# A change to a kernel

A Trainium2 kernel in raw Bass. Each change is traced through the code before it is run; then its result is given, and at the end why.

## The inputs

From the reference program:

~~~python
kernel_name = 'mk_conv_attn_hybrid_d2_conv_nchw128_r2_6cfd5d'
~~~

The reference program's inputs, by name, type and shape:

~~~text
x: float32 [2, 64, 32, 32]
L0_conv_Wq: float32 [64, 64]
L0_conv_bq: float32 [64]
L0_conv_Wk: float32 [64, 64]
L0_conv_bk: float32 [64]
L0_conv_Wv: float32 [64, 64]
L0_conv_bv: float32 [64]
L0_conv_Wo: float32 [64, 64]
L0_conv_bo: float32 [64]
L0_conv_gn_w: float32 [64]
L0_conv_gn_b: float32 [64]
L1_attn_v_matrix: float32 [4, 8, 1, 64, 64]
L1_attn_q_matrix: float32 [4, 8, 1, 64, 64]
L1_ffn_router_w: float32 [64, 8]
L1_ffn_router_b: float32 [8]
L1_ffn_expert_w: float32 [8, 64, 64]
L1_ffn_expert_b: float32 [8, 64]
~~~

## The kernel

This version passes the check below. Parts that the changes do not touch are left out, as marked.

~~~python
from contextlib import ExitStack
from concourse import mybir
ALU = mybir.AluOpType
ACT = mybir.ActivationFunctionType
AX_X = mybir.AxisListType.X
AX_XY = mybir.AxisListType.XY
AX_XYZ = mybir.AxisListType.XYZ
F32 = mybir.dt.float32
F32R = mybir.dt.float32r
BF16 = mybir.dt.bfloat16
U32 = mybir.dt.uint32
P = 128
B = 2
C = 64
N = 1024
H = 8
DH = C // H
NH = 512
HALVES = N // NH
TT = N // P
QB = 256
QT = QB // P
PP = H // 2
BLOCKS = [(b, pp, qh) for b in range(B) for pp in range(PP) for qh in range(HALVES)]
UNITS = TT * len(BLOCKS)
HT = NH // P
VW = 32
VU = 16
V_COLS = VW + VU
LAYERS = 4
NHEAD = 8
E = 8
SCALE = float(DH) ** -0.5
EPS = 1e-5
PARTS = 3
HG = 4
MAX_ROW = 96
SPLIT = 2
OPERAND_LOADS = 10
COMBOS = SPLIT * SPLIT
HEAD_AT = 64
TOP_ROW = COMBOS * DH
HALF_ROWS = 64
SCORE_ROWS = TOP_ROW + SPLIT
CHUNKS = (("q", 0), ("k", 0), ("k", 1), ("q", 1))
BY_POOL_CHUNK = 3
CHUNK_BANKS = (4, 5, 6, 7)
SECOND_BANK = 2
WARM_COLS = 256
SMALL_BANK = 3
FIRST_IDLE = 30
TOGETHER = 2
RUNS = UNITS // TOGETHER
RUNS_OF = TT // TOGETHER
PAIRS_OF = 2 * TOGETHER
PHASE = 3
VALUES_LAG = 4
MAX_BANKS = 4
ROWS_AHEAD = 3
LEAD = TT + 2
CATCH_UP = (0, 1)
V_TILES = {2: (0, 1), 5: (1, 3), 6: (3, 5), 7: (5, 7), 8: (7, 8)}
FILL = 8
DIRECT = 2
NORM_LAG = 3
NORM_GROUPS = ((0, 6), (6, 12))
NORM_AFTER = 5
LAST = len(BLOCKS) - 1
OUT_GROUPS = [(blk, blk + 1) for blk in range(0, LAST - 1, 2)] + [(LAST - 1,), (LAST,)]
OUT_OF = {blk: o for o, blks in enumerate(OUT_GROUPS) for blk in blks}
LAST_OUT = len(OUT_GROUPS) - 1
LATE = LAST_OUT - 2
LATE_BLOCKS = OUT_GROUPS[LATE][0]
ATTN_T_BANKS = (6, 0, 4)
ST_BANKS = (4, 5, 6)
WIDE_BANKS = (0, 4, 2)
WIDE_SMALL = 6
PV_BANK = 7
P_RING = 8
IN_REST = 10
IN_GATES = 12
PROJ_BANKS = (1, 3, 2)
QUARTER = N // P // 4
LN1_ORDER = (2, 3, 0, 1)
PIECES = ((0, 4), (4, 6), (6, 8))
ZT_BANK = 6
YT_BANKS = (0, 1, 2, 3)
GT_BANKS = (4, 5)
GB_BANKS = (0, 1, 2, 3, 4, 5)
MOE_BANKS = (6, 7)
OUT_PIECES = ((0, NH), (NH, NH + QB), (NH + QB, N))
MOE = [(c, b, k) for c in range(2) for k in range(E // 2) for b in range(B)]
BY_POOL = [i for i in range(B, len(MOE) - B) if i % 3 == 2]
BY_DVE = [i for i in range(len(MOE)) if i not in BY_POOL]
SCALED = 6
def conv_attn_hybrid_kernel(nc, x, wqk, sel, wv, wo, cols, bv_row, vt, q_pairs, router, expw, expb, rb_row, consts, cbf, ones, out):
    with ExitStack() as ctx:
        def sb(name, shape, dt=F32):
            return ctx.enter_context(nc.sbuf_tensor(name, shape, dt))
        def sem(name):
            return ctx.enter_context(nc.semaphore(name))
        parts_dram = nc.dram_tensor("parts_scratch", (B, SPLIT, P, N), F32, kind="Internal").ap()
        psum = ctx.enter_context(nc.psum_tensor("psum", [P, 8, 512], F32))
# ... lines 104 to 144 left out
        o_sb = sb("o_sb", [P, 2, QB])
        o_tok = sb("o_tok", [P, len(BLOCKS), HT * 2, DH + 1])
        rden = sb("rden", [P, len(BLOCKS), HT, 2])
        attn = sb("attn", [P, TT, B, C])
        spare_q = early
        y = spare_q[:, 0:2 * N].rearrange("p (t b u c) -> p t b u c", t=TT, b=B, u=2)
        yt2 = spare_q[:, 2 * N:4 * N].rearrange("p (b n) -> p b n", b=B)
        res = spare_q[:, 4 * N:5 * N]
        scaled = spare_q[:, 5 * N:5 * N + SCALED * NH].rearrange("p (i n) -> p i n", n=NH)
        spare = probs[:].rearrange("p u j n -> p (u j n)").rearrange("p (a n) -> p a n", n=N)
# ... lines 155 to 173 left out
        u_l = sb("u_l", [P, C])
        tt_l = sb("tt_l", [P, C])
        tt_f = sb("tt_f", [P, C])
        cen_rw = sb("cen_rw", [P, P + B * E])
        lg, lg2, cand, hot1, hot2, gates, gate_rest = (
            spare[:, 0, i * TT * B * E:(i + 1) * TT * B * E].rearrange("p (a e) -> p a e", e=E) for i in range(7))
        m1 = sb("m1", [P, TT * B])
        m2 = sb("m2", [P, TT * B])
        pick = sb("pick", [P, TT * B])
        dlt = sb("dlt", [P, TT * B])
        ed = sb("ed", [P, TT * B])
        gate1 = sb("gate1", [P, TT * B])
        gate_part = sb("gate_part", [P, TT, P], BF16)
        gate_t = spare[:, 5, 0:N // 2].bitcast(BF16)
        expb_part = sb("expb_part", [P, 3, P], BF16)
        expb_rest = sb("expb_rest", [P, P])
        names = (
            "warm w_rep_zero in_x0 in_x1 in_w in_cols in_eye in_wqk1 in_v in_c in_bv idle_ready eye_rep_ready k_units_ready tops_zero marks_ready w_rep_ready k_rep_ready rep_part_ready fill_ready padded in_fill "
            "eps_ready attn_t_by_act v_middle_zero share_ready halves_zero in_gates maxima_done small_full rep_cols_ready rep_full rep_act rep_dve rep_pool first_row_in ident_r_ready v_out parts0 parts0_in parts1 in_rest zeroed_v v_ready qk_full v_full "
            "slot_full slot_free st_full st_done rden_ready normed late_rows_full late_row_in late_t_full late_normed last_full last_normed attn_t_full attn_t_copied pv_done o_copied out_written pool_chain max_split "
            "dve_chain proj_full crw_full crw_ready mean_ready off_full mean_full neg_mean_ready off_sq_ready var_full centred off_avg_ready "
            "x_shifted t1_ready cen1_full sq1_ready z_ready gram0_full zt_full zt_ready gv_full gv_act gv_dve "
            "m_full w_ready u_full u_ready tt_full tt_ready gram_full gram_ready tt_n_full tt_n_ready tt_cen_full tt_cen_ready cen2_full sq2_ready "
            "y_ready yt_full yt_ready logits_read delta_ready exp2_ready gate_zeroed gate_split gt_full "
            "gt0_ready var_ready root_ready rstd_ready gt1_ready gb_full gb_copied scaled_dve scaled_pool moe_done out_done expb_split").split()
        S = {n: sem(n) for n in names}
        ops_in = [sem(f"ops_in{slot}") for slot in range(B * PP)]
        mrow_in = [sem(f"mrow_in{i}") for i in range(2)]
        parts_out = [sem(f"parts_out{b}") for b in range(B)]
        def max_jobs(g):
            start = LEAD + TOGETHER * (g + sum(e < g for e in CATCH_UP))
            return [v for v in range(start, start + TOGETHER * (1 + (g in CATCH_UP))) if v < UNITS]
        def rep_rows(tile, w, i):
            return tile[:, w, HEAD_AT * i:HEAD_AT * i + TOP_ROW].rearrange("p (r d) -> p r d", d=DH)
        def head_weights(w, i):
            return (wqk_sb[:, 0:1, :].rearrange("p o (d v) -> p o d v", d=DH)[:, :, :, w * H + i]
                    .broadcast_to([P, COMBOS, DH]))
        def head_units(w, i):
            return (ident.rearrange("p (o d v) -> p o d v", o=1, d=DH)[:, :, :, w * H + i]
                    .broadcast_to([P, COMBOS, DH]))
        def max_of(v):
            blk, k = divmod(v, TT)
            return blk, k // 2, 1 - k % 2
        def scores_of(g):
            a, b = TOGETHER * g, TOGETHER * g + 1
            return [(a, 0), (b, 0), (a, 1), (b, 1)] if max_jobs(g) else [(a, 0), (a, 1), (b, 0), (b, 1)]
        def ends_phase(p):
            return p % PHASE == PHASE - 1
        def phase_end_from(p):
            return p + (PHASE - 1 - p) % PHASE
        FIRST_WIDE = min(g for g in range(RUNS) if not max_jobs(g))
        WIDE_PAIR = PAIRS_OF * FIRST_WIDE
# ... lines 226 to 235 left out
        def rows_pair(blk):
            return phase_end_from(PAIRS_OF * (RUNS_OF * blk - ROWS_AHEAD) + PAIRS_OF - 1)
        def output_pair(o):
            return out_done_at[o] + 2 * PHASE
        SECOND_ROWS = phase_end_from(PAIRS_OF * len(CATCH_UP))
        def small_jobs(p):
            jobs = []
            if p == SECOND_ROWS:
                jobs.append(("max_r", 1, 0))
            jobs += [("out_t", o, 0) for o in out_done_at if o < LATE and output_pair(o) == p]
            jobs += [("max_t", blk, 0) for blk in range(DIRECT, LAST) if rows_pair(blk) == p]
            return jobs
        ST_JOBS = [("max_r", 0, 0)]
        for g in range(RUNS):
# ... lines 250 to 255 left out
            if g in CATCH_UP:
                ST_JOBS.append(("qk", CATCH_UP.index(g), 0))
        st_index = {job: q for q, job in enumerate(ST_JOBS)}
        first_wide = min(n for kind, n, _ in ST_JOBS if kind == "unit")
        wide_at = st_index["unit", first_wide, 0]
        def st_banks(q):
            kind, n, _ = ST_JOBS[q]
            if kind == "unit":
                bank = WIDE_BANKS[(n - first_wide) % len(WIDE_BANKS)]
                return (bank, bank + 1)
            return (ST_BANKS[q % len(ST_BANKS)],)
        def st_before(q):
            return max((p for p in range(q) if set(st_banks(p)) & set(st_banks(q))), default=-1)
# ... lines 269 to 272 left out
        def divided_at(blk):
            return [(first, end) for first, end in NORM_GROUPS if end - 1 + NORM_LAG == blk]
        def exp_of(u, h):
            return st_index["unit", u, 0] if u >= first_wide else st_index["scores", u, h]
        block = ctx.enter_context(nc.Block())
        @block.sync
        def _(sp):
# ... lines 280 to 286 left out
            def ones_rows(b):
                sp.wait_ge(S["fill_ready"], 1)
                sp.wait_ge(S["padded"], 2 * (b + 1))
                slots = slice(1, PP) if b == 0 else slice(PP, B * PP)
                for i in range(2):
                    at = HEAD_AT * i + TOP_ROW
                    sp.dma_start(kop[at:at + SPLIT, slots, :].rearrange("p a (c n) -> p (a c) n", n=NH).bitcast(F32),
                                 fill[:, 0:1, :].broadcast_to([SPLIT, HALVES * (slots.stop - slots.start), NH])
                                 ).then_inc(S["in_fill"], 16)
            def store_parts(b):
                sp.wait_ge(S[f"parts{b}"], HALVES)
                for s in range(SPLIT):
                    sp.dma_start(parts_dram[b, s, :, :], part[s][:, b, :]).then_inc(parts_out[b], 16)
            def operands(slot):
                b, pp = divmod(slot, PP)
                sp.wait_ge(parts_out[b], 16 * SPLIT)
                rows = parts_dram[b].rearrange("s (d v) n -> (s d) v n", d=DH)
                for i in range(2):
                    q, k = 2 * pp + i, H + 2 * pp + i
                    for op, v, at, first, size in ((qop, q, 0, 0, 2 * DH), (kop, k, 0, 0, 2 * DH),
                                                   (qop, q, 2 * DH, 0, 2 * DH), (kop, k, 2 * DH, DH, DH),
                                                   (kop, k, 3 * DH, 0, DH)):
                        to = HEAD_AT * i + at
                        sp.dma_start(op[to:to + size, slot, :].bitcast(F32),
                                     rows[first:first + size, v, :]).then_inc(ops_in[slot], 16)
            def max_rows(i):
                b, pp, qh = BLOCKS[i]
                sp.wait_ge(S["st_done"], st_index["max_t", i, 0] + 1)
                for h in range(2):
                    at = HEAD_AT * h + TOP_ROW
                    sp.dma_start(qop[at:at + SPLIT, b * PP + pp, qh * NH:(qh + 1) * NH].bitcast(F32),
                                 max_row[h * SPLIT * HT:(h + 1) * SPLIT * HT, i % 2, :]).then_inc(mrow_in[i % 2], 16)
# ... lines 319 to 332 left out
            operands(5)
            max_rows(6)
            operands(6)
            max_rows(7)
            operands(7)
            for at, source in ((weight_sb[:], consts[:, 6 * P:6 * P + E]), (cen_rw[:, 0:P], consts[:, P:2 * P]),
                               (rw_sb[:], router), (wo_sb[:], wo), (expw_sb[:], expw),
                               (rb_sb[:], rb_row),
                               (eye2_sb[:], consts[:, 6 * P + E:])):
                sp.dma_start(at, source).then_inc(S["in_rest"], 16)
            max_rows(8)
            sp.dma_start(vt_sb[:], vt).then_inc(S["in_rest"], 16)
            max_rows(9)
            sp.dma_start(q_pair[:], q_pairs).then_inc(S["in_rest"], 16)
            sp.wait_ge(S["halves_zero"], 2)
            for b in range(B):
                for part_ in range(3):
                    to, at = b * HALF_ROWS + part_ * E, (part_ * B + b) * E
                    sp.dma_start(expb_sb[to:to + E, :], expb[at:at + E, :]).then_inc(S["in_gates"], 16)
                    sp.dma_start(select[to:to + E, :, :],
                                 cbf[at:at + E, (1 + b * (E // 2)) * P:(1 + (b + 1) * (E // 2)) * P]
                                 .rearrange("p (k n) -> p k n", n=P)).then_inc(S["in_gates"], 16)
            for i in range(10, LAST):
                max_rows(i)
            for n, (first, end) in enumerate(OUT_PIECES):
                sp.wait_ge(S["out_done"], n + 1)
                sp.dma_start(out[:, first:end], res[:, first:end]).then_inc(S["out_written"], 16)
            sp.wait_ge(S["out_written"], 16 * len(OUT_PIECES))
        @block.tensor
        def _(pe):
            pe.wait_ge(S["idle_ready"], 1)
            for _ in range(FIRST_IDLE):
                nc.tensor.matmul(psum[:, ST_BANKS[0], 0:P], idle[:, 0:P], idle[:],
                                 start=True, stop=True, skip_group_check=True)
            def rep_constants():
                pe.wait_ge(S["eye_rep_ready"], 2)
                pe.wait_ge(S["k_units_ready"], 2)
                pe.wait_ge(S["in_cols"], 16)
                for w in range(2):
                    last = nc.tensor.matmul(psum[:, SMALL_BANK, w:w + 1], eye_rep[:, w, :], cols_sb[:, 0:1],
                                            start=True, stop=True, skip_group_check=True)
                last.then_inc(S["small_full"], 1)
            def replicated(i, bank, first, end):
                what, hf = CHUNKS[i]
                nc.tensor.matmul(psum[:, bank, 0:end - first], w_rep[:, int(what == "k"), :],
                                 x_sb[:, hf * NH + first:hf * NH + end], start=True, stop=True).then_inc(S["rep_full"], 1)
            pe.wait_ge(S["w_rep_ready"], 1)
            pe.wait_ge(S["in_x0"], 16)
            replicated(0, CHUNK_BANKS[0], 0, QB)
# ... lines 382 to 388 left out
            def queries_and_keys(b, hf, bank):
                return nc.tensor.matmul(psum[:, bank, :], wqk_sb[:, b, :], x_sb[:, hf * NH:(hf + 1) * NH],
                                        start=True, stop=True)
            def half_queries_and_keys(b, hf, c, bank):
                return nc.tensor.matmul(psum[:, bank, c * QB:(c + 1) * QB], wqk_sb[:, b, :],
                                        x_sb[:, hf * NH + c * QB:hf * NH + (c + 1) * QB], start=True, stop=True,
                                        skip_group_check=True)
            def v_tiles(first, end):
                for t in range(first, end):
                    last = nc.tensor.matmul(psum[:, 6 + t // 4, (t % 4) * P:(t % 4 + 1) * P], x_sb[:, t * P:(t + 1) * P],
                                            wv_sb[:], start=True, stop=True, skip_group_check=True)
                    if t % 4 == 3:
                        last.then_inc(S["v_full"], 1)
# ... lines 402 to 423 left out
            def st_free(job):
                q = st_index[job]
                if st_before(q) >= 0:
                    pe.wait_ge(S["st_done"], st_before(q) + 1)
                return st_banks(q)[0]
# ... lines 429 to 456 left out
            def rows_of_max(blk, bank):
                pe.wait_ge(S["max_split"], blk + 1)
                for t in range(HT):
                    last = nc.tensor.matmul(psum[:, bank, t * P:(t + 1) * P], max_wide[:, t, :], ident_r[:],
                                            start=True, stop=True, skip_group_check=True)
                return last
            def first_rows(blk):
                rows_of_max(blk, st_free(("max_r", blk, 0))).then_inc(S["st_full"], 1)
            def fill(n, bank, at, start):
                for _ in range(n):
                    nc.tensor.matmul(psum[:, bank, at:at + P], idle[:, 0:P], idle[:],
                                     start=start, stop=True, skip_group_check=True)
            def maxima_to_rows(blk):
                pe.wait_ge(S["max_split"], blk + 1)
                bank = st_free(("max_t", blk, 0))
                nc.tensor.transpose(psum[0:SPLIT * 2 * HT, bank, 0:P], max_part[:, blk % 2, :, :, :].rearrange("p h s t -> p (h s t)"),
                                    ident).then_inc(S["st_full"], 1)
            def output_to_tokens(o, bank):
                pe.wait_ge(S["o_copied"], o + 1)
                for q in range(QT):
                    last = nc.tensor.transpose(psum[:, bank, q * P:(q + 1) * P],
                                               o_sb[:, o % 2, q * P:(q + 1) * P], ident)
                return last
            def attn_to_channels(i):
                if i == 0:
                    pe.wait_ge(S["slot_free"], HALVES * UNITS)
                    pe.wait_ge(S["normed"], LATE_BLOCKS)
                    pe.wait_ge(S["late_normed"], LAST_OUT - LATE)
                else:
                    pe.wait_ge(S["last_normed"], 1)
                for q, tile in enumerate(range(*PIECES[i])):
                    last = nc.tensor.transpose(psum[:, ATTN_T_BANKS[i], q * P:(q + 1) * P], attn[:, tile, :, :], ident)
                last.then_inc(S["attn_t_full"], 1)
# ... lines 490 to 515 left out
            def values_until(n):
                while half_units[0] < n:
                    u, first = divmod(half_units[0], 2)
                    end = 2 if first or half_units[0] + 2 <= n else 1
                    values(u, first, end)
                    half_units[0] += end - first
            def small_work(p):
                for kind, n, _ in small_jobs(p):
                    if kind == "max_r":
                        first_rows(n)
                    elif kind == "max_t":
                        maxima_to_rows(n)
                    else:
                        output_to_tokens(n, st_free((kind, n, 0))).then_inc(S["st_full"], 1)
            def after_pair(p):
                if p == SECOND_ROWS:
                    small_work(p)
                if p in values_goal:
                    values_until(values_goal[p])
                if p != SECOND_ROWS:
                    small_work(p)
            def keep_warm(n, bank):
                for _ in range(n):
                    nc.tensor.matmul(psum[:, bank, 0:WARM_COLS], ident_bf, cbf_sb[:, 1:1 + WARM_COLS // P, :],
                                     start=True, stop=True, skip_group_check=True)
# ... lines 541 to 553 left out
            for v in range(LEAD):
# ... lines 555 to 563 left out
                elif v == 6:
                    pe.wait_ge(S["rep_act"], len(CHUNKS) + 1)
                if v in V_TILES:
                    v_tiles(*V_TILES[v])
# ... lines 568 to 608 left out
            def units(first, end):
                for u in range(first, end):
                    for h in range(2):
                        scores(u, h)
            def late_output(o):
                if o == LATE:
                    pe.wait_ge(S["late_row_in"], 2)
                else:
                    pe.wait_ge(S["late_normed"], o - LATE)
                output_to_tokens(o, WIDE_SMALL).then_inc(S["late_t_full"], 1)
# ... lines 619 to 647 left out
            def column(bank, left, right, start, stop):
                return nc.tensor.matmul(psum[:, bank, 0:1], left, right, start=start, stop=stop, skip_group_check=True)
            def subtract_mean(i):
                first, end = PIECES[i]
                n = (end - first) * P
                nc.tensor.matmul(psum[:, PROJ_BANKS[i], 0:n], ident, neg_mean[:].broadcast_to([P, n]),
                                 start=False, stop=True, skip_group_check=True).then_inc(S["centred"], 1)
# ... lines 655 to 675 left out
            def image(b):
                return slice(b * C, (b + 1) * C)
# ... lines 678 to 683 left out
            def tokens_to_channels(first):
                for t in range(first, first + 2):
                    last = nc.tensor.transpose(psum[:, ZT_BANK, (t % 4) * P:(t % 4 + 1) * P], z[:, t, :], ident)
                if t % 4 == 3:
                    last.then_inc(S["zt_full"], 1)
            def by_image(bank, left, right):
                for b in range(B):
                    last = nc.tensor.matmul(psum[image(b), bank, 0:C], left[image(b), :], right[image(b), :],
                                            start=True, stop=True, skip_group_check=True)
                return last
# ... lines 694 to 738 left out
            def residual(c):
                nc.tensor.matmul(psum[:, MOE_BANKS[c], :], ident, t1[:, c * NH:(c + 1) * NH],
                                 start=False, stop=False, skip_group_check=True)
# ... lines 742 to 758 left out
            for c in range(2):
# ... lines 760 to 763 left out
                last.then_inc(S["gt_full"], 1)
            pe.wait_ge(S["gt0_ready"], 1)
            pe.wait_ge(S["expb_split"], 1)
            def gate_bank_free(i):
                if i < len(GB_BANKS) and GB_BANKS[i] in YT_BANKS:
                    pe.wait_ge(S["yt_ready"], YT_BANKS.index(GB_BANKS[i]) + 1)
                if i < len(GB_BANKS) and GB_BANKS[i] == GT_BANKS[1]:
                    pe.wait_ge(S["gt1_ready"], 1)
                if i == len(MOE) // 2:
                    pe.wait_ge(S["gt1_ready"], 1)
                r = i - len(GB_BANKS)
                if r in BY_DVE:
                    pe.wait_ge(S["scaled_dve"], BY_DVE.index(r) + 1)
                elif r >= 0:
                    pe.wait_ge(S["gb_copied"], BY_POOL.index(r) + 1)
            def gates_over_rows(i):
                c, b, k = MOE[i]
                rows = slice(b * HALF_ROWS, (b + 1) * HALF_ROWS)
                nc.tensor.matmul(psum[:, GB_BANKS[i % len(GB_BANKS)], :], select[rows, k, :],
                                 gate_t[rows, c * NH:(c + 1) * NH], start=True, stop=True).then_inc(S["gb_full"], 1)
            def expert_bias(c):
                for s in range(3):
                    nc.tensor.matmul(psum[:, MOE_BANKS[c], :], expb_part[:, s, :],
                                     gate_t[:, c * NH:(c + 1) * NH], start=False, stop=False,
                                     skip_group_check=True)
            def experts(first, end):
                for pair in range(first, end, B):
                    for r in range(pair, pair + B):
                        if r in BY_DVE:
                            pe.wait_ge(S["scaled_dve"], BY_DVE.index(r) + 1)
                        else:
                            pe.wait_ge(S["scaled_pool"], BY_POOL.index(r) + 1)
                    for r in range(pair, pair + B):
                        c, b, k = MOE[r]
                        nc.tensor.matmul(psum[b * C:(b + 1) * C, MOE_BANKS[c], :], expw_sb[:, k, :],
                                         scaled[:, r % SCALED, :], start=False, stop=k == E // 2 - 1,
                                         skip_group_check=True).then_inc(S["moe_done"], 1)
            def broadcasts(first, end):
                for pair in range(first, end, B):
                    for i in range(pair, pair + B):
                        gate_bank_free(i)
                    for i in range(pair, pair + B):
                        gates_over_rows(i)
# ... lines 807 to 816 left out
        def _(pool):
# ... lines 818 to 831 left out
            def pad(b):
                slots = slice(1, PP) if b == 0 else slice(PP, B * PP)
                for n, op in enumerate((qop, kop)):
                    nc.gpsimd.memset(op[:, slots, :].bitcast(U32), 0).then_inc(S["padded"], 1)
                    pool.wait_ge(S["padded"], 2 * b + n + 1)
            pad(0)
            for hf in range(HALVES):
                at = slice(hf * NH, (hf + 1) * NH)
                pool.wait_ge(S["parts0_in"], 2 * (hf + 1))
                nc.gpsimd.tensor_tensor(part[1][:, 0, at].bitcast(F32R), rest[:, 0, at], part[0][:, 0, at],
                                        ALU.subtract).then_inc(S["parts0"], 1)
            pool.wait_ge(S["rep_act"], len(CHUNKS) + 1)
            nc.gpsimd.tensor_tensor(qop[:, 0, NH:], rep_q1, rep_part[:, BY_POOL_CHUNK, :], ALU.add).then_inc(S["rep_pool"], 1)
            chain = [3]
            def link(ins):
                chain[0] += 1
                ins.then_inc(S["pool_chain"], 1)
                pool.wait_ge(S["pool_chain"], chain[0])
            split_done = {}
            def split(first, parts, rest_, last_inc):
                link(nc.gpsimd.tensor_copy(parts[0], first))
                link(nc.gpsimd.tensor_tensor(rest_, first, parts[0], ALU.subtract))
                link(nc.gpsimd.tensor_copy(parts[1], rest_))
                nc.gpsimd.tensor_tensor(parts[2], rest_, parts[1], ALU.subtract).then_inc(S[last_inc], 1)
                split_done[last_inc] = split_done.get(last_inc, 0) + 1
                pool.wait_ge(S[last_inc], split_done[last_inc])
            def normalize(blk):
                b, pp, qh = BLOCKS[blk]
                pool.wait_ge(S["rden_ready"], blk + 1)
                dst = attn[:, qh * HT:(qh + 1) * HT, b, pp * 2 * DH:(pp + 1) * 2 * DH]
                nc.gpsimd.tensor_tensor(dst.rearrange("p t (h d) -> p t h d", h=2),
                                        o_tok[:, blk, :, 0:DH].rearrange("p (t h) d -> p t h d", h=2),
                                        rden[:, blk, :, :].rearrange("p t (h o) -> p t h o", o=1)
                                        .broadcast_to([P, HT, 2, DH]), ALU.mult).then_inc(S["normed"], 1)
# ... lines 866 to 916 left out
            for n, i in enumerate(BY_POOL):
                c, b, k = MOE[i]
                pool.wait_ge(S["gb_copied"], n + 1)
                if i >= SCALED:
                    pool.wait_ge(S["moe_done"], i - SCALED + 1)
                if n == 0:
                    pool.wait_ge(S["yt_ready"], 4)
                nc.gpsimd.tensor_tensor(scaled[:, i % SCALED, :], gate_copy[:, n % 2, :],
                                        yt2[:, b, c * NH:(c + 1) * NH], ALU.mult).then_inc(S["scaled_pool"], 1)
                pool.wait_ge(S["scaled_pool"], n + 1)
        @block.scalar
        def _(act):
# ... lines 929 to 933 left out
            for i in range(2):
                nc.scalar.activation(rep_rows(w_rep, 1, i), head_weights(1, i), ACT.Copy).then_inc(S["k_rep_ready"], 1)
            def first_part(i, bank, first, end):
                what, hf = CHUNKS[i]
                w = int(what == "k")
                nc.scalar.activation(rep_part[:, i, first:end].bitcast(F32R), psum[:, bank, 0:end - first], ACT.Identity,
                                     bias=rep_cols[:, 4 + w:5 + w], scale=rep_cols[:, 2 + w:3 + w]).then_inc(S["rep_act"], 1)
# ... lines 941 to 960 left out
            for hf in range(2):
                act.wait_ge(S["v_full"], hf + 1)
                nc.scalar.activation(v_aug[:, 4 * hf:4 * hf + 4, :, :, VU:VU + DH].rearrange("p t b h d -> p t (b h) d"),
                                     psum[:, 6 + hf, :].rearrange("p (t h d) -> p t h d", t=4, d=DH),
                                     ACT.Copy).then_inc(S["v_out"], 1)
            def copy_output(o):
                act.wait_ge(S["pv_done"], TT * (OUT_GROUPS[o][-1] + 1))
                if o == LAST_OUT:
                    act.wait_ge(S["late_t_full"], 1)
                elif o >= 2:
                    act.wait_ge(S["st_full"], st_index["out_t", o - 2, 0] + 1)
                nc.scalar.activation(o_sb[:, o % 2, :], psum[:, PV_BANK, 0:QB], ACT.Copy).then_inc(S["o_copied"], 1)
            for q, (kind, n, h) in enumerate(ST_JOBS):
                act.wait_ge(S["st_full"], q + 1)
                bank = st_banks(q)[0]
# ... lines 976 to 982 left out
                elif kind == "max_r":
                    b, pp, qh = BLOCKS[n]
                    for i in range(2):
                        at = HEAD_AT * i + TOP_ROW
                        last = nc.scalar.activation(qop[at:at + SPLIT, b * PP + pp, qh * NH:(qh + 1) * NH],
                                                    psum[at:at + SPLIT, bank, :], ACT.Copy)
                        if i == 0:
                            last.then_inc(S["first_row_in"], 1)
                elif kind == "max_t":
                    if n >= DIRECT + 2:
                        act.wait_ge(mrow_in[n % 2], 32 * ((n - DIRECT) // 2))
                    last = nc.scalar.activation(max_row[:, n % 2, :], psum[0:SPLIT * 2 * HT, bank, 0:P], ACT.Copy)
                elif kind == "qk":
                    last = nc.scalar.activation(rest[:, 1, n * NH:(n + 1) * NH], psum[:, bank, :], ACT.Identity,
                                                bias=cols_sb[:, 0:1])
                else:
                    blks = OUT_GROUPS[n]
                    last = nc.scalar.activation(o_tok[:, blks[0]:blks[-1] + 1, :, :].rearrange("p u a d -> p a u d"),
                                                psum[:, bank, 0:QT * P].rearrange("p (a u v) -> p a u v", u=2, v=VU)[:, :, :, 0:DH + 1],
                                                ACT.Copy)
                last.then_inc(S["st_done"], 1)
                if q in copies_behind:
# ... lines 1005 to 1010 left out
            nc.scalar.activation(attn_t[:, first * P:end * P], psum[:, ATTN_T_BANKS[2], 0:(end - first) * P],
                                 ACT.Copy).then_inc(S["attn_t_by_act"], 1)
            act.wait_ge(S["crw_full"], 1)
            nc.scalar.activation(cen_rw[:, P:], psum[:, 6, 0:B * E], ACT.Copy).then_inc(S["crw_ready"], 1)
            def roots(i, n):
                act.wait_ge(S["var_ready"], i)
                nc.scalar.activation(root[:, 0:n], ssq[:, 0:n], ACT.Abs_reciprocal_sqrt, bias=eps_col[:], scale=1.0 / C).then_inc(S["root_ready"], 1)
            act.wait_ge(S["off_full"], 1)
            nc.scalar.activation(off_sq[:], psum[:, 4, 0:1], ACT.Square).then_inc(S["off_sq_ready"], 1)
            act.wait_ge(S["var_full"], 1)
            nc.scalar.activation(root[:, 0:1], psum[:, 5, 0:1], ACT.Abs_reciprocal_sqrt, bias=eps_col[:]).then_inc(S["root_ready"], 1)
            for n, i in enumerate(LN1_ORDER):
                act.wait_ge(S["cen1_full"], n + 1)
                nc.scalar.activation(sq[:, QUARTER * i:QUARTER * (i + 1), :],
# ... lines 1025 to 1027 left out
            for l in range(LAYERS):
                act.wait_ge(S["gv_full"], 2 * l + 1)
                for k in range(0, NHEAD // 2, 2):
                    nc.scalar.activation(gv[:, 0, k:k + 2, :],
                                         psum[:, 7, k * C:(k + 2) * C].rearrange("p (j c) -> p j c", c=C),
                                         ACT.Copy).then_inc(S["gv_act"], 1)
                act.wait_ge(S["tt_full"], l + 1)
                nc.scalar.activation(tt_l[:] if l < LAYERS - 1 else tt_f[:], psum[:, 7, 0:C],
                                     ACT.Copy).then_inc(S["tt_ready"], 1)
                if l < 2:
                    act.wait_ge(S["zt_full"], l + 1)
                    nc.scalar.activation(z_t[:, l * NH:(l + 1) * NH], psum[:, ZT_BANK, :], ACT.Copy).then_inc(S["zt_ready"], 1)
            act.wait_ge(S["tt_n_full"], 1)
            nc.scalar.activation(tt_n[:], psum[:, 0, 0:C], ACT.Copy).then_inc(S["tt_n_ready"], 1)
            for i in range(4):
                act.wait_ge(S["cen2_full"], i + 1)
# ... lines 1044 to 1046 left out
            nc.scalar.activation(warm[:, 1:2], warm[:, 0:1], ACT.Exp).then_inc(S["warm"], 1)
            act.wait_ge(S["logits_read"], 1)
            for t in range(TT):
                if t == TT - 3:
                    act.wait_ge(S["delta_ready"], 1)
                    nc.scalar.activation(ed[:], dlt[:], ACT.Exp).then_inc(S["exp2_ready"], 1)
                for b in range(B):
                    nc.scalar.activation(y[:, t, b, :, :],
                                         cen[:, t:t + 1, b * C:(b + 1) * C].broadcast_to([P, 2, C]), ACT.Copy,
                                         scale=rstd[:, t * B + b:t * B + b + 1]).then_inc(S["y_ready"], 1)
            for i in range(4):
                c, b = divmod(i, 2)
                act.wait_ge(S["yt_full"], i + 1)
                nc.scalar.activation(yt2[:, b, c * NH:(c + 1) * NH], psum[:, YT_BANKS[i], :],
                                     ACT.Copy).then_inc(S["yt_ready"], 1)
            act.wait_ge(S["gt_full"], 2)
            nc.scalar.activation(gate_t[:, NH:], psum[:, GT_BANKS[1], 0:NH // 2].bitcast(BF16),
                                 ACT.Copy).then_inc(S["gt1_ready"], 1)
            for n, i in enumerate(BY_POOL):
                act.wait_ge(S["gb_full"], i + 1)
                if n >= 2:
                    act.wait_ge(S["scaled_pool"], n - 1)
                nc.scalar.activation(gate_copy[:, n % 2, :], psum[:, GB_BANKS[i % len(GB_BANKS)], :],
                                     ACT.Copy).then_inc(S["gb_copied"], 1)
        @block.vector
        def _(dve):
            V = nc.vector
            chain = [0]
            def link(ins):
                chain[0] += 1
                ins.then_inc(S["dve_chain"], 1)
                dve.wait_ge(S["dve_chain"], chain[0])
            V.memset(idle[:].bitcast(U32), 0).then_inc(S["idle_ready"], 1)
            V.memset(warm[:], 0.0).then_inc(S["warm"], 1)
            V.memset(w_rep[:], 0.0).then_inc(S["w_rep_zero"], 1)
            V.memset(fill[:, 0, :], 1.0).then_inc(S["fill_ready"], 1)
            V.memset(tops[:], 0.0).then_inc(S["tops_zero"], 1)
            V.memset(eps_col[:], EPS).then_inc(S["eps_ready"], 1)
            V.memset(v_aug[:, TT // 2:3 * TT // 4, :, :, :], 0.0).then_inc(S["v_middle_zero"], 1)
            dve.wait_ge(S["w_rep_zero"], 1)
            dve.wait_ge(S["in_w"], 16)
            for i in range(2):
                last = V.tensor_copy(rep_rows(w_rep, 0, i), head_weights(0, i))
            last.then_inc(S["w_rep_ready"], 1)
            dve.wait_ge(S["pool_chain"], 1)
            dve.wait_ge(S["in_eye"], 16)
            for i in range(2):
                V.tensor_copy(rep_rows(eye_rep, 1, i), head_units(1, i)).then_inc(S["k_units_ready"], 1)
            by_head = ident.rearrange("p (i a) -> p i a", i=2)
# ... lines 1096 to 1114 left out
            def second_part(i, bank, first, end):
                what, hf = CHUNKS[i]
                w = int(what == "k")
                V.scalar_tensor_tensor(out=(kop if w else qop)[:, 0, hf * NH + first:hf * NH + end],
                                       in0=psum[:, bank, 0:end - first], scalar=rep_cols[:, w:w + 1],
                                       in1=rep_part[:, i, first:end], op0=ALU.add, op1=ALU.add).then_inc(S["rep_dve"], 1)
# ... lines 1121 to 1127 left out
            def denominators(blk):
                for first, end in divided_at(blk):
                    dve.wait_ge(S["st_done"], st_index["out_t", OUT_OF[end - 1], 0] + 1)
                    V.reciprocal(rden[:, first:end, :, :].rearrange("p k t h -> p k (t h)"),
                                 o_tok[:, first:end, :, DH]).then_inc(S["rden_ready"], end - first)
            def both_halves(blk):
                i = blk % 2
                dve.wait_ge(S["slot_free"], HALVES * TT * (blk + 1))
                if blk >= 2:
                    dve.wait_ge(S["max_split"], blk - 1)
                V.tensor_tensor(negmax[:, i, :], half_max[:, i, 0, :], half_max[:, i, 1, :], ALU.min).then_inc(S["maxima_done"], 1)
# ... lines 1139 to 1153 left out
            def late_copy(o):
                dve.wait_ge(S["pv_done"], TT * (OUT_GROUPS[o][-1] + 1))
                dve.wait_ge(S["st_full"], st_index["out_t", o - 2, 0] + 1)
                V.tensor_copy(o_sb[:, o % 2, :], psum[:, PV_BANK, 0:QB]).then_inc(S["o_copied"], 1)
            def divided(out, bank):
                blks = OUT_GROUPS[out]
                o = psum[:, bank, 0:QT * P].rearrange("p (t h u v) -> p t h u v", t=HT, h=2, u=2)
                for place, blk in enumerate(blks):
                    last = V.reciprocal(rden[:, blk, :, :], o[:, :, :, place, DH])
                link(last)
                for place, blk in enumerate(blks):
                    b, pp, qh = BLOCKS[blk]
                    last = V.tensor_tensor(attn[:, qh * HT:(qh + 1) * HT, b, pp * 2 * DH:(pp + 1) * 2 * DH]
# ... lines 1167 to 1170 left out
            def late_normalize(o):
                dve.wait_ge(S["late_t_full"], o - LATE + 1)
                divided(o, WIDE_SMALL).then_inc(S["late_normed"], 1)
# ... lines 1174 to 1181 left out
            late_copy(LATE + 1)
            dve.wait_ge(S["rep_full"], len(CHUNKS) + 1)
            dve.wait_ge(S["qk_full"], HALVES)
            dve.wait_ge(S["v_full"], 2)
# ... lines 1186 to 1188 left out
            def copy_channels(i):
                first, end = PIECES[i]
                dve.wait_ge(S["attn_t_full"], i + 1)
                V.tensor_copy(attn_t[:, first * P:end * P],
                              psum[:, ATTN_T_BANKS[i], 0:(end - first) * P]).then_inc(S["attn_t_copied"], 1)
            def statistics(i):
                first, end = PIECES[i]
                dve.wait_ge(S["proj_full"], i + 1)
                for n in range(first // QT, end // QT):
                    at = n * QB - first * P
                    last = V.bn_stats(bn[:, n, :], psum[:, PROJ_BANKS[i], at:at + QB])
                return last
# ... lines 1201 to 1210 left out
            def reciprocal_roots(norm):
                link(V.tensor_scalar(var_eps[:], ssq[:], -0.5 / C, -0.5 * EPS, ALU.mult, ALU.add))
                dve.wait_ge(S["root_ready"], norm + 1)
                link(V.tensor_tensor(newton[:], root[:], root[:], ALU.mult))
                link(V.tensor_tensor(newton[:], newton[:], var_eps[:], ALU.mult))
                return V.scalar_tensor_tensor(out=rstd[:], in0=newton[:], scalar=1.5, in1=root[:], op0=ALU.add, op1=ALU.mult)
            y0, w, h = root[:, 0:1], newton[:, 0:1], newton[:, 1:2]
            dve.wait_ge(S["root_ready"], 1)
            V.scalar_tensor_tensor(out=w, in0=y0, scalar=-0.5, in1=y0, op0=ALU.mult, op1=ALU.mult).then_inc(S["dve_chain"], 1)
            V.tensor_tensor(h, y0, cols_sb[:, 2:3], ALU.mult).then_inc(S["dve_chain"], 1)
# ... lines 1221 to 1231 left out
            def token_rstd(norm):
                for n, i in enumerate(LN1_ORDER if norm == 1 else range(4)):
                    dve.wait_ge(S[f"sq{norm}_ready"], n + 1)
                    last = V.tensor_reduce(ssq[:, 4 * i:4 * i + 4],
                                           sq[:, QUARTER * i:QUARTER * (i + 1), :].rearrange("p t (b c) -> p (t b) c", b=B),
                                           AX_X, ALU.add)
                last.then_inc(S["var_ready"], 1)
                dve.wait_ge(S["var_ready"], norm)
                return reciprocal_roots(norm)
            link(token_rstd(1))
# ... lines 1242 to 1261 left out
            V.tensor_copy(tt_cen[:], psum[:, 1, 0:P + B * E]).then_inc(S["tt_cen_ready"], 1)
            token_rstd(2).then_inc(S["rstd_ready"], 1)
            dve.wait_ge(S["rstd_ready"], 1)
            G8 = TT * B // 2
            def halves(step):
                for c in range(2):
                    dve.wait_ge(S["dve_chain"], chain[0] - 1)
                    chain[0] += 1
                    step(c).then_inc(S["dve_chain"], 1)
            def of(v, c):
                return v[:, c * G8:(c + 1) * G8]
            def over_e(v, c):
                return of(v, c).rearrange("p (a o) -> p a o", o=1).broadcast_to([P, G8, E])
            def over_tokens(v):
                return v[:].rearrange("p (o e) -> p o e", o=1).broadcast_to([P, G8, E])
# ... lines 1277 to 1283 left out
            def largest_of(logits, largest):
                halves(lambda c: V.tensor_reduce(of(largest, c), of(logits, c), AX_X, ALU.max))
            def weigh_places(logits, largest):
                halves(lambda c: V.tensor_tensor(of(cand, c), of(logits, c), over_e(largest, c), ALU.is_equal))
                halves(lambda c: V.tensor_tensor(of(cand, c), of(cand, c), over_tokens(weight_sb), ALU.mult))
                halves(lambda c: V.tensor_reduce(of(pick, c), of(cand, c), AX_X, ALU.max))
            def one_hot(hot):
                halves(lambda c: V.tensor_tensor(of(hot, c), over_tokens(weight_sb), over_e(pick, c), ALU.is_equal))
# ... lines 1292 to 1309 left out
            dve.wait_ge(S["gate_zeroed"], 1)
            def by_tile(v, c):
                return of(v, c).rearrange("p (t b) e -> p t b e", b=B)
            def gp(s, c):
                return gate_part[:, c * TT // 2:(c + 1) * TT // 2, :].rearrange("p t (b r) -> p t b r", b=B)[:, :, :, s * E:(s + 1) * E]
            halves(lambda c: V.tensor_copy(gp(0, c), by_tile(gates, c)))
            halves(lambda c: V.tensor_tensor(by_tile(gate_rest, c), by_tile(gates, c), gp(0, c), ALU.subtract))
            halves(lambda c: V.tensor_copy(gp(1, c), by_tile(gate_rest, c)))
            for c in range(2):
                dve.wait_ge(S["dve_chain"], chain[0] - 1 + c)
                V.tensor_tensor(gp(2, c), by_tile(gate_rest, c), gp(1, c), ALU.subtract).then_inc(S["gate_split"], 1)
            dve.wait_ge(S["gt_full"], 1)
            V.tensor_copy(gate_t[:, 0:NH], psum[:, GT_BANKS[0], 0:NH // 2].bitcast(BF16)).then_inc(S["gt0_ready"], 1)
            for n, i in enumerate(BY_DVE):
                c, b, k = MOE[i]
                dve.wait_ge(S["gb_full"], i + 1)
                dve.wait_ge(S["yt_ready"], 2 * c + b + 1)
                if i >= SCALED:
                    dve.wait_ge(S["moe_done"], i - SCALED + 1)
                V.tensor_tensor(scaled[:, i % SCALED, :], psum[:, GB_BANKS[i % len(GB_BANKS)], :],
                                yt2[:, b, c * NH:(c + 1) * NH], ALU.mult).then_inc(S["scaled_dve"], 1)
            dve.wait_ge(S["moe_done"], len(MOE) // 2)
            V.tensor_copy(res[:, 0:NH], psum[:, MOE_BANKS[0], :]).then_inc(S["out_done"], 1)
            dve.wait_ge(S["moe_done"], len(MOE))
            for first, end in OUT_PIECES[1:]:
                V.tensor_copy(res[:, first:end], psum[:, MOE_BANKS[1], first - NH:end - NH]).then_inc(S["out_done"], 1)
def kernel(**inputs):
    import numpy as np
    import concourse.bacc as bacc
    from concourse.bass_utils import run_bass_kernel_spmd
    f32 = np.float32
    get = {k.removeprefix("L0_conv_").removeprefix("L1_"): np.asarray(v, f32) for k, v in inputs.items()}
    def diag(a, n=B):
        out = np.zeros((n * a.shape[0], n * a.shape[1]), a.dtype)
        for i in range(n):
            out[i * a.shape[0]:(i + 1) * a.shape[0], i * a.shape[1]:(i + 1) * a.shape[1]] = a
        return out
    x = get["x"].reshape(P, N)
    def by_channel(q, k):
        return np.stack([q, k]).reshape(2, H, DH, -1).transpose(2, 0, 1, 3).reshape(P, -1)
    qk = by_channel(get["Wq"], get["Wk"]).T
    wqk = np.zeros((P, B, P), f32)
    for b in range(B):
        wqk[b * C:(b + 1) * C, b] = qk
    cols = np.stack([by_channel(get["bq"], get["bk"])[:, 0]] + [np.tile(get[n], B) for n in ("bo", "gn_w", "gn_b")], 1)
    bv_row = np.broadcast_to(np.tile(get["bv"], B), (P, P))
    v, q = get["attn_v_matrix"][:, :, 0], get["attn_q_matrix"][:, :, 0]
    by_parity = v.reshape(LAYERS, NHEAD // 2, 2, C, C)
    vt = np.tile(by_parity.transpose(4, 0, 2, 1, 3).reshape(C, LAYERS, 2, NHEAD // 2 * C), (B, 1, 1, 1))
    q_pairs = q.reshape(LAYERS, NHEAD // 2, 2, C, C).transpose(2, 4, 0, 1, 3).reshape(P, LAYERS, NHEAD // 2, C)
# ... lines 1360 to 1362 left out
    expb[:3 * B * E] = np.tile(diag(get["ffn_expert_b"]), (3, 1))
# ... lines 1364 to 1368 left out
    consts = np.concatenate([eye, centre, -avg, avg, diag(np.ones((C, C), f32)), eye * (N * NHEAD),
                             np.broadcast_to(np.arange(E, 0, -1, dtype=f32), (P, E)), np.tile(np.eye(C, dtype=f32), (B, 1))], 1)
# ... lines 1371 to 1388 left out
    for name, a in dict(x=x, wqk=wqk, sel=take.astype(bf), wv=diag(get["Wv"].T.copy()), wo=diag(get["Wo"].T.copy()), cols=cols, bv_row=bv_row, vt=vt,
# ... lines 1390 to 1393 left out
        args.append(nc.dram_tensor(f"in_{name}", a.shape, mybir.dt.from_np(a.dtype), kind="ExternalInput").ap())
    args.append(nc.dram_tensor("out", (P, N), F32, kind="ExternalOutput").ap())
# ... lines 1396 to 1399 left out
~~~

## The check

Each version is built for the chip and then run in the instruction-level simulator with its race detector on. The run must end, and the outputs must be finite and agree with the reference within bounds. A version can fail by a data race, a semaphore race, a deadlock, NaN or inf, wrong values, a read of memory that it has not written, or a refusal by the build. The simulator fills memory that was never written with NaN and refuses most reads of bytes that still belong to an earlier tile. The race detector takes semaphore waits and drains, with what follows from them, as order. Queue order serves between TensorE's matmuls and transposes, except in the row-tile case below; on another engine it does not order a compute instruction's write after an earlier compute instruction's read, whatever the distance. It also counts as data races, when nothing orders them, two engines on one PSUM bank and 32-partition quadrant, reads included; two matmuls from different row tiles of one tiling mode into one bank and quadrant; and two Pool instructions in which different Q7 cores both read or both write the same 16 partitions, the cores being counted from each operand's start partition. A wait on an engine's compute instruction covers its earlier compute instructions. Most reads of SBUF or PSUM bytes last written under another tensor's name are refused, padding included.

## Change 1, to the kernel above

~~~diff
--- before.py
+++ after.py
@@ -354,7 +354,7 @@
                                  .rearrange("p (k n) -> p k n", n=P)).then_inc(S["in_gates"], 16)
             for i in range(10, LAST):
                 max_rows(i)
-            for n, (first, end) in enumerate(OUT_PIECES):
+            for n, (first, end) in enumerate(OUT_PIECES[:2]):
                 sp.wait_ge(S["out_done"], n + 1)
                 sp.dma_start(out[:, first:end], res[:, first:end]).then_inc(S["out_written"], 16)
             sp.wait_ge(S["out_written"], 16 * len(OUT_PIECES))
@@ -1068,6 +1068,9 @@
                     act.wait_ge(S["scaled_pool"], n - 1)
                 nc.scalar.activation(gate_copy[:, n % 2, :], psum[:, GB_BANKS[i % len(GB_BANKS)], :],
                                      ACT.Copy).then_inc(S["gb_copied"], 1)
+            first, end = OUT_PIECES[2]
+            act.wait_ge(S["out_done"], 3)
+            nc.scalar.dma_start(out[:, first:end], res[:, first:end]).then_inc(S["out_written"], 16)
         @block.vector
         def _(dve):
             V = nc.vector
~~~

### Trace

1. The hunks, in the diff's order.
- Hunk 1: the SP store loop runs over `OUT_PIECES[:2]` instead of all three pieces. It touches `out_done`, `out_written`, `res` and `out`. The final wait `16 * len(OUT_PIECES)` is unchanged.
- Hunk 2: at the end of the ScalarE block, a wait `out_done >= 3` and a DMA of `res[:, 768:1024]` to `out[:, 768:1024]`, adding 16 to `out_written`. It assigns the Python names `first, end`.

2. The pieces. With NH = 512, QB = 256 and N = 1024, `OUT_PIECES` is ((0, 512), (512, 768), (768, 1024)). SP now stores columns 0:512 and 512:768, and ScalarE stores 768:1024. Every column of `out` is written once, and the three destinations are disjoint, so the DMAs need no order among themselves.

3. Who increments `out_done`? Only VectorE does so in the printed lines.
- `V.tensor_copy(res[:, 0:NH], psum[:, MOE_BANKS[0], :])`, after `moe_done >= 8`, brings it to 1.
- After `moe_done >= 16`, the copy of bank 7 columns 0:256 into `res[:, 512:768]` brings it to 2.
- The copy of bank 7 columns 256:512 into `res[:, 768:1024]` brings it to 3.

The Trainium skill, "PSUM — Partial Sum Buffer", states that the VectorE queue is strict FIFO and that an increment attached to an engine instruction fires on its completion. All three increments are attached to the copies.

4. Does the new DMA read `res[:, 768:1024]` before it is written? `act.wait_ge(S["out_done"], 3)` needs all three increments, so the third copy has completed whatever their order. The bytes are last written through `res`, a view of `early`, and read through that same view. The source is SBUF, not PSUM, and both sides are fp32.

5. Is a DMA from ScalarE legal? The Trainium skill, "DMA: Bandwidth & Descriptors", states that a DMA issued from ACT is HWDGE like one from SP, and that only casts and accumulation need GpSimd. This copy has neither. It moves 128 partitions of 256 × 4 = 1024 contiguous bytes, far below the descriptor limit. The SP DMA that was removed had the same shape.

6. Can two waiters on `out_done` conflict? SP waits for 1, then 2. ScalarE waits for 3. Waits read the value and do not consume it, and no printed line clears it. The value 1 is met by the first copy, and 2 by the first two, since a wait on an engine's compute instruction covers its earlier compute instructions. The value 3 is the total.

7. Can different increments meet the `out_written` wait? It now has issuers on two queues.
- Trip n = 0: SP, +16.
- Trip n = 1: SP, +16.
- ScalarE: +16.

The same DMA page warns that DMAs in flight on one semaphore can fill an intermediate count for one another, because completion is not FIFO. The only printed wait is `sp.wait_ge(S["out_written"], 16 * len(OUT_PIECES))`, which is 48, as `len(OUT_PIECES)` is still 3. That is the full sum, reachable only when all three DMAs have posted all 16. No intermediate value is waited on, so completion order is immaterial. Whether the builder objects to one semaphore fed from two HWDGE queues, the Trainium skill does not say.

8. Is there a cycle? The new ScalarE wait comes after its last `gb_copied` increment. `BY_POOL` takes i in 2..13 with i % 3 == 2, which gives [2, 5, 8, 11], so four copies precede it. `out_done` = 3 needs `moe_done` = 16. That needs `scaled_pool` up to 4, hence `gb_copied` = 4, plus `yt_ready` and `gt1_ready`. `gb_copied`, `yt_ready` and `gt1_ready` are all issued on ScalarE before the new wait. VectorE never waits on `out_written`. SP reaches its wait for 48 after two DMAs, and ScalarE's DMA depends on nothing that SP does from there on. The chain is open.

9. The neighbours on ScalarE. The preceding activation reads bank `GB_BANKS[11 % 6]` = 5 and writes `gate_copy[:, 1, :]`. The DMA touches neither. Nothing follows it in the block. Nothing writes `res` after the third copy in the printed VectorE lines, which end there.

10. The names and the removed wait. `first, end` are already locals of the ScalarE function, used for the `attn_t` copy earlier, whose assignment is left out. Assigning them at the end changes no earlier use. The dropped SP wait `out_done >= 3` guarded only the third store. SP still ends behind that store through the count of 48.

11. Weighing. No fault was found in the printed lines. The riskiest new access is ScalarE's read of `res[:, 768:1024]`, closed by `act.wait_ge(S["out_done"], 3)`. Next is `out_written` fed from two queues, closed by the wait for the full 48. What remains is the possibility that the builder or detector rejects the shared semaphore. The version is expected to pass.

Verdict before the run: it passes the check (chance of passing: 88 in 100).

### Result

The version passed the check.

## Why change 1 passed

A near version failed with a data race:

~~~text
PsumBankConflict: PSUM bank conflict (core 0): Activation READ(psum) and the earlier DVE READ(psum) both use PSUM bank 7, partitions 0-31, and nothing orders them: the earlier instruction is DVE instruction #422 and engine Activation is only synchronized with DVE instructions through #420.
Prior Instruction I-4628 : DVE TensorCopy wait:S[moe_done]>=16 out=[dt.float32@early_set+4608:[[8192, 128], [1, 256]]] in=[dt.float32@psum_set+3584:[[4096, 128], [1, 256]]]  update:S[out_done]++1
[cut]
~~~

From that version to this one:

~~~diff
--- before.py
+++ after.py
@@ -196,5 +196,5 @@
             "m_full w_ready u_full u_ready tt_full tt_ready gram_full gram_ready tt_n_full tt_n_ready tt_cen_full tt_cen_ready cen2_full sq2_ready "
             "y_ready yt_full yt_ready logits_read delta_ready exp2_ready gate_zeroed gate_split gt_full "
-            "gt0_ready var_ready root_ready rstd_ready gt1_ready gb_full gb_copied scaled_dve scaled_pool moe_done out_done out_by_act expb_split").split()
+            "gt0_ready var_ready root_ready rstd_ready gt1_ready gb_full gb_copied scaled_dve scaled_pool moe_done out_done expb_split").split()
         S = {n: sem(n) for n in names}
         ops_in = [sem(f"ops_in{slot}") for slot in range(B * PP)]
@@ -1070,8 +1070,5 @@
                                      ACT.Copy).then_inc(S["gb_copied"], 1)
             first, end = OUT_PIECES[2]
-            act.wait_ge(S["moe_done"], len(MOE))
-            nc.scalar.activation(res[:, first:end], psum[:, MOE_BANKS[1], first - NH:end - NH],
-                                 ACT.Copy).then_inc(S["out_by_act"], 1)
-            act.wait_ge(S["out_by_act"], 1)
+            act.wait_ge(S["out_done"], 3)
             nc.scalar.dma_start(out[:, first:end], res[:, first:end]).then_inc(S["out_written"], 16)
         @block.vector
@@ -1338,6 +1335,6 @@
             V.tensor_copy(res[:, 0:NH], psum[:, MOE_BANKS[0], :]).then_inc(S["out_done"], 1)
             dve.wait_ge(S["moe_done"], len(MOE))
-            first, end = OUT_PIECES[1]
-            V.tensor_copy(res[:, first:end], psum[:, MOE_BANKS[1], first - NH:end - NH]).then_inc(S["out_done"], 1)
+            for first, end in OUT_PIECES[1:]:
+                V.tensor_copy(res[:, first:end], psum[:, MOE_BANKS[1], first - NH:end - NH]).then_inc(S["out_done"], 1)
 def kernel(**inputs):
     import numpy as np
~~~

The change moves only the issue of the third store. Both reads of `psum[:, MOE_BANKS[1], ...]` (bank 7) stay on VectorE, and the new ScalarE lines touch only SBUF, `res[:, 768:1024]`. The line that orders that access is `act.wait_ge(S["out_done"], 3)`: the third increment sits on the copy that writes those columns. The SP wait `16 * len(OUT_PIECES)` = 48 is the full sum of the three DMAs, and the Trainium skill, "DMA: Bandwidth & Descriptors", states that only a full count means the data has landed.

The near version had ScalarE copy the last piece out of bank 7 itself, behind `act.wait_ge(S["moe_done"], len(MOE))` alone. VectorE's copy, I-4628, waits for the same `moe_done >= 16`, so both start from one event. Its operands match: PSUM offset 3584 = 7 × 512, and `early` offset 4608 = 4 × 1024 + 512, 256 columns. The Activation instruction is cut from the message. It is likely the removed `activation` on columns 256:512.

The deciding rule is in the message and in the Trainium skill, "PSUM — Partial Sum Buffer", which agree: two engines with nothing to order them on one bank and quadrant conflict, even when both read. The page adds that disjoint columns of the bank do not help. Keeping both copies on VectorE removes the second engine. A run on the chip: not run.

The trace in hindsight. Step 4 decided it: the wait for 3 covers the writer, and the source is SBUF, so the new ScalarE lines never enter bank 7, which ScalarE reads only earlier, as in `psum[:, 7, 0:C]`. Step 7 closed the count of 48.

Step 5 misstates the DMA page with "only casts and accumulation need GpSimd": that page also assigns indirect transfers to GPSIMD. This copy is direct, so the finding stands.

Step 10 rested on left-out lines for `first, end` being locals, and step 8's "VectorE never waits on `out_written`" covers printed lines only. The pass settles both, and the doubt of steps 7 and 11: build and detector accept one semaphore fed from the SP and ScalarE queues.

To carry over. When the tail of an output store moves to another engine, check whether that engine reads only SBUF behind the full count of the writer's semaphore, or also reads a PSUM bank that VectorE is still reading. Disjoint columns of one bank and quadrant do not separate two engines.
